# A change to a kernel

A Trainium2 kernel in raw Bass. Each change is traced through the code before it is run; then its result is given, and at the end why.

## The inputs

From the reference program:

~~~python
kernel_name = 'mk_prb_d2_jaxref_r8_7497d0'
~~~

The reference program's inputs, by name, type and shape:

~~~text
L0_attn_x: float32 [1, 2048, 128]
L0_attn_wq: float32 [1024, 128]
L0_attn_w_kv_down: float32 [64, 128]
L0_attn_w_k_up: float32 [1024, 64]
L0_attn_w_v_up: float32 [1024, 64]
L0_attn_wo: float32 [128, 1024]
L0_ffn_weight: float32 [128, 128]
L0_ffn_ln_gamma: float32 [128]
L0_ffn_ln_beta: float32 [128]
L1_attn_q_weight: float32 [128, 16, 8]
L1_attn_v_weight: float32 [128, 16, 8]
L1_attn_out_w: float32 [128, 128]
L1_attn_out_b: float32 [128]
L1_ffn_cn_w1: float32 [128, 128]
L1_ffn_cn_b1: float32 [128]
L1_ffn_cn_w2: float32 [128, 64]
L1_ffn_cn_b2: float32 [64]
L1_ffn_cn_w3: float32 [64, 32]
L1_ffn_cn_b3: float32 [32]
L1_ffn_cn_w4: float32 [32, 1]
L1_ffn_cn_b4: float32 [1]
L1_ffn_gc_w1: float32 [128, 64]
L1_ffn_gc_b1: float32 [64]
L1_ffn_gc_w2: float32 [64, 32]
L1_ffn_gc_b2: float32 [32]
L1_ffn_gc_w3: float32 [32, 1]
L1_ffn_gc_b3: float32 [1]
L1_ffn_adaptive_range: float32 [1]
~~~

## The kernel

This version passes the check below. Parts that the changes do not touch are left out, as marked.

~~~python
from contextlib import ExitStack
import concourse.bass as bass
from concourse import mybir
F32 = mybir.dt.float32
BF16 = mybir.dt.bfloat16
F16 = mybir.dt.float16
I32 = mybir.dt.int32
ALU = mybir.AluOpType
ACT = mybir.ActivationFunctionType
AX = mybir.AxisListType
P = 128
S = 2048
D = 128
H = 16
HD = 64
L = 64
PAIRS = H // 2
CH = 512
NCH = S // CH
NT = S // P
UNITS = sum((4 * c + 4) // 2 for c in range(NCH))
LAG = 3
WORK_BANKS = 3
HIGH_LAG = 2
WB = P + HD
WCOLS = PAIRS * WB
# ... lines 27 to 31 left out
LCOLS = 2 * L + 2
LOW = L + 2
TWIST_SIGNS = (1.0, -1.0, -1.0, 1.0)
# ... lines 35 to 40 stand in the diff
MAXES = len(PIECES)
PER_SLOT = 2
AHEAD = 13
ROPES = 2 * NCH
# ... lines 45 to 56 left out
    first, second, last = [], [], []
# ... lines 58 to 84 left out
BODY = plan(range(START, SLOTS + START), 0, True)
LAST = plan(range(START, SLOTS + START), 0, False)
BEFORE = len(PROLOGUE) + len(in_order(plan(range(START), 0, True)))
FIRST = (len(in_order(BODY)) - BEFORE) % WORK_BANKS
# ... lines 89 to 94 stand in the diff
    with ExitStack() as ctx:
        def sb(name, shape, dt=F32):
            return ctx.enter_context(nc.sbuf_tensor(name, shape, dt))
        def ps(name, shape):
            return ctx.enter_context(nc.psum_tensor(name, shape, F32))
        def sem(name):
            return ctx.enter_context(nc.semaphore(name))
        ST = ps("ST", [P, 3, CH])
        WK = ps("WK", [P, WORK_BANKS, CH])
        OO = ps("OO", [P, 2, CH])
        OU, RS = OO[:, 0, :], OO[:, 1, :]
        X = sb("X", [P, NT, D])
        XN = sb("XN", [P, NT, D])
        ACC = sb("ACC", [P, NT, D])
        XNT = sb("XNT", [P, S])
        XH = sb("XH", [P, S], F16)
        XL = sb("XL", [P, S], F16)
        LT = sb("LT", [P, S], F16)
        LS = sb("LS", [P, NT, LCOLS], F16)
        COS = sb("COS", [P, S])
        SIN = sb("SIN", [P, S])
        WQH = sb("WQH", [P, WCOLS + WB], F16)
        WQL = sb("WQL", [P, WCOLS + WB], F16)
        WKH = sb("WKH", [P, WCOLS + WB], F16)
        WKL = sb("WKL", [P, WCOLS + WB], F16)
        GGH = sb("GGH", [P, PAIRS * D], F16)
        GGL = sb("GGL", [P, PAIRS * D], BF16)
        MA = sb("MA", [P, mats.shape[1]])
        CO = sb("CO", [P, cols.shape[1]])
        RW = sb("RW", [1, rows.shape[1]])
        QS = sb("QS", [P, 2, S], F16)
        QM = sb("QM", [HD + 1, 2, S], F16)
        KK = sb("KK", [P, 2, S], F16)
        KL = sb("KL", [HD + 1, 2, S], F16)
        SG = sb("SG", [P, 4, S], F16)
        PR = sb("PR", [P, PBUF, 2, CH])
        PL = sb("PL", [P, PBUF, 2, CH], F16)
        ON = sb("ON", [P, NT, 2, L])
        OTH = sb("OTH", [P, 2, CH], F16)
        OTL = sb("OTL", [P, 2, CH], F16)
        RL = sb("RL", [P, 2, 4])
        MP = sb("MP", [P, NT, 4])
        NM = sb("NM", [P, NT])
        MT = sb("MT", [4, 2, P], F16)
        ST6 = sb("ST6", [P, NT, 6])
        MV = sb("MV", [P, NT, 2])
        SD = sb("SD", [P, NT])
# ... lines 142 to 150 stand in the diff
        MK = sb("MK", [P, 2, P], BF16)
        EPSC = sb("EPSC", [P, 2])
        WT = sb("WT", [P, 2 * D])
        M1 = sb("M1", [P, 2, D])
        RAW = PR[:, :, :, :].rearrange("p b j n -> p (b j n)")
        WQ = RAW[:, 0:WCOLS]
        WKU = RAW[:, WCOLS:2 * WCOLS]
        WV = ON[0:HD, 0:H // 2, :, :].rearrange("p t j l -> p (t j) l")
        WO = PL[0:HD, :, :, :].bitcast(F32).rearrange("p b j n -> p (b j n)").rearrange("p (h m) -> p h m", h=H)
        Z = XN
        ZT = XNT
        RB = XN[:, :, :].rearrange("p (b t) d -> p b (t d)", b=RB_BUFS)
        RB0 = ACC[:, :, :].rearrange("p (b t) d -> p b (t d)", b=RB_BUFS)
        TW = SG[:, 0:2, :].bitcast(F32).rearrange("p a n -> p (a n)")
        H1 = PR[:, :, 0, :]
        H2 = PR[:, 0:2, 1, :]
        S0 = XN[:, :, :].rearrange("p (c t) d -> p c (t d)", c=NCH)
# ... lines 168 to 174 stand in the diff
        NB = (WK[:, 0, :], WK[:, 1, :], OU, RS)
# ... lines 176 to 200 stand in the diff
        rope_product, rope_swapped = sem("rope_product"), sem("rope_swapped")
        high_ready, low_ready = sem("high_ready"), sem("low_ready")
# ... lines 203 to 211 left out
        rl_ready, acc_ready = sem("rl_ready"), sem("acc_ready")
        x1_stats, x1_std, x1n, x1t, x1t_copied = (sem("x1_stats"), sem("x1_std"), sem("x1n"), sem("x1t"),
                                                  sem("x1t_copied"))
        m1_ready, m1_copied = sem("m1_ready"), sem("m1_copied")
# ... lines 216 to 222 left out
        def first_block(w):
            return w[:, 0:WB]
# ... lines 225 to 228 left out
        def bank_read(kind, a, e, i, back=0):
            if kind == "rope":
                return rope_product, i * (2 * ROPES) + ((e // 2 - back) * (2 * ROPES) + a + 1)
# ... lines 232 to 234 left out
                return mt_copied, i * (2 * NCH) + ((e - 2 * back) * NCH + a + 1)
            chunks = (e // 2 - back) * NCH + a + 1
# ... lines 237 to 253 stand in the diff
                sp.wait_ge(low_ready, i * (2 * NCH) + (n + NCH))
                if pair_:
                    sp.wait_ge(scores_ready, 2 * (i * SLOTS + (slot + 1) * UNITS))
                for at, of in STACKS[slot]:
                    sp.dma_start(QS[at:at + HD // 2, slot, :], SG[of:of + HD // 2, 0, :]).then_inc(stacked[slot], 16)
                    sp.dma_start(QS[HD + at:HD + at + HD // 2, slot, :], SG[of:of + HD // 2, 1, :]).then_inc(stacked[slot], 16)
            def stack_k(slot, i, pair_):
                n = pair_ * (2 * NCH)
                sp.wait_ge(high_ready, i * (2 * NCH) + (n + 2 * NCH))
                for at, of in STACKS[slot]:
                    sp.dma_start(KK[at:at + HD // 2, slot, :], SG[of:of + HD // 2, 2, :]).then_inc(stacked[slot], 16)
                    sp.dma_start(KK[HD + at:HD + at + HD // 2, slot, :], SG[of:of + HD // 2, 2, :]).then_inc(stacked[slot], 16)
# ... lines 266 to 306 left out
            for c in range(NCH):
                sp.wait_ge(y_done, c + 1)
                sp.dma_start(out.rearrange("(t p) d -> p t d", p=P)[:, 4 * c:4 * c + 4, :],
                             X[:, 4 * c:4 * c + 4, :]).then_inc(stored, 16)
            sp.wait_ge(stored, 16 * NCH)
        @block.tensor
        def _(pe):
            def tile_T(src_tile, c, copied, n):
                bank = B4[c]
# ... lines 316 to 340 stand in the diff
                    if h % 8 == 0:
                        pe.wait_ge(zt_copied, h // 8 + 1)
                    q0, n = h % 2 * L, h // 2
                    mm = pe.matmul(GG_BANKS[n // 4][q0:q0 + L, n % 4 * D:(n % 4 + 1) * D], WV[:, h, :], WO[:, h, :],
                                   start=True, stop=True, skip_group_check=True)
# ... lines 346 to 352 stand in the diff
                    for t in range(4):
                        mm = pe.transpose(ZT_BANKS[c][:, t * P:(t + 1) * P], Z[:, 4 * c + t, :], mat(IDENT))
                    mm.then_inc(zt_ready, 1)
            def ffn(c):
                pe.wait_ge(wf_ready, 1)
                pe.wait_ge(gg_used, 2)
                pe.wait_ge(z_ready, 1)
                if c >= 2:
                    pe.wait_ge(acc_ready, c - 1)
                for t in range(4):
                    mm = pe.matmul(FFN_BANKS[c][:, t * P:(t + 1) * P],
# ... lines 364 to 366 left out
            def rope(kind, c, n, block_, swapped=0):
                bank = WK[:, bank_of(n), :]
                cs = slice(c * CH, (c + 1) * CH)
                def w(t):
                    at = block_ * WB + swapped * HD
                    return t[:, at:at + P] if isinstance(block_, int) else t[:, bass.ds(at, P)]
                if kind == 0:
                    pe.matmul(bank, w(WQH), XH[:, cs], start=True, stop=False)
                    pe.matmul(bank, w(WQH), XL[:, cs], start=False, stop=False)
                    mm = pe.matmul(bank, w(WQL), XH[:, cs], start=False, stop=True)
                else:
                    pe.matmul(bank, w(WKH), LT[:, cs], start=True, stop=False)
                    mm = pe.matmul(bank, w(WKL), LT[:, cs], start=False, stop=True)
                mm.then_inc(rope_ready, 1)
# ... lines 381 to 444 left out
            def pair(i, slots, more, before=None):
# ... lines 446 to 469 left out
                for w, (first, second, last) in slots.items():
# ... lines 471 to 489 left out
                    for use in last:
                        work(*use)
            pe.wait_ge(const_ready, 1)
            for n, (kind, a) in enumerate(PROLOGUE):
                if n >= WORK_BANKS:
# ... lines 495 to 518 stand in the diff
                        pe.sem_inc(unit_summed, PBUF)
                        pe.wait_ge(stacked_low[0], STACKED // 2)
                        pe.wait_ge(kl_ready, 1)
                    if SCORES_AFTER <= a < SCORES_AFTER + LAG:
# ... lines 523 to 525 left out
                            pe.wait_ge(mrow_stacked[c % 2], 16)
                        scores(g, 0, 0)
# ... lines 528 to 534 stand in the diff
            pair(PAIRS - 1, LAST, False)
            pe.wait_ge(normed, H * NCH)
            pe.wait_ge(probs_ready, 2 * H * UNITS)
            pe.wait_ge(acc_ready, PAIRS * NCH + NCH)
            def layer_1(n):
                cs = slice(n % NCH * CH, (n % NCH + 1) * CH)
# ... lines 541 to 546 left out
            def layer_2(cyc, p):
                pe.wait_ge(h1_ready, cyc * NCH + 2 * p + 2)
                for j in range(2):
                    mm = pe.matmul(NB[2 * p][64 * j:64 * j + 64, :], mat(CW2, P, 64), H1[:, 2 * p + j, :],
# ... lines 551 to 623 left out
        def _(v):
            chain = [0]
            def link(ins):
                chain[0] += 1
                ins.then_inc(dve, 1)
                v.wait_ge(dve, chain[0])
# ... lines 630 to 717 stand in the diff
                    v.wait_ge(gg_high, q + 1)
                    v.scalar_tensor_tensor(out=GGL[:, at], in0=GG_BANKS[q], scalar=SC[:, 6:7], in1=GGH[:, at],
                                           op0=ALU.mult, op1=ALU.subtract).then_inc(gg_used, 1)
            def add_ffn(c):
                if c == 0:
                    v.wait_ge(low_ready, 2 * NCH)
                v.wait_ge(ffn_ready, c + 1)
                v.scalar_tensor_tensor(out=ACC[:, 4 * c:4 * c + 4, :].rearrange("p t d -> p (t d)"),
                                       in0=FFN_BANKS[c], scalar=SC[:, 5:6],
# ... lines 727 to 733 stand in the diff
                v.tensor_reduce(MP[:, t, k // CH:k // CH + 1], WK[:, bank_of(n), 0:w], AX.X, ALU.max)\
                    .then_inc(piece_done, 1)
            def best_of(c, i, e):
                v.wait_ge(piece_done, (i * (2 * MAXES) + e * MAXES) + max(p for p, d in CHUNK_MAXED.items() if d == c) + 1)
                v.tensor_reduce(NM[:, 4 * c:4 * c + 4], MP[:, 4 * c:4 * c + 4, 0:c + 1], AX.X, ALU.max)\
# ... lines 739 to 794 left out
            def stats(c):
# ... lines 796 to 799 left out
                for t in range(4 * c, 4 * c + 4):
                    last = v.bn_aggr(MV[:, t, :], ST6[:, t, :])
                last.then_inc(x1_stats, 1)
            def pair(i, slots, more):
                for w, (first, second, last) in slots.items():
# ... lines 805 to 809 left out
                    works(last, i)
                    for kind, c, e, _ in first:
                        if kind == "out" and e == 1 and not more and c < NCH - 1:
                            stats(c)
# ... lines 814 to 831 stand in the diff
                        best_of(CHUNK_MAXED[a], 0, 0)
                    if a in between:
# ... lines 834 to 839 stand in the diff
                    mrow_copy(a, n, a)
# ... lines 841 to 847 left out
            for t in range(NT):
                v.tensor_scalar(XN[:, t, :], ACC[:, t, :], MV[:, t, 0:1], RD[:, t:t + 1],
                                ALU.subtract, ALU.mult).then_inc(x1n, 1)
# ... lines 851 to 863 left out
            for cyc in range(CYCLES):
                for c in range(NCH):
# ... lines 866 to 872 left out
                    last = v.tensor_scalar(TW[:, cs], TW[:, cs], TC[:, 1:2], None, ALU.mult)
                link(last)
                for c in range(NCH):
                    cs = slice(c * CH, (c + 1) * CH)
                    v.wait_ge(th_ready, cyc * NCH + c + 1)
                    prod = v.tensor_tensor(TH[:, c, :], TH[:, c, :], TW[:, cs], ALU.mult)
                    if cyc < CYCLES - 1:
                        link(prod)
                        v.tensor_tensor(COS[:, cs], S0[:, c, :], TH[:, c, :], ALU.add).then_inc(cn_out, 1)
                    else:
                        prod.then_inc(cn_out, 1)
            for c in range(NCH):
                v.wait_ge(y_ready, c + 1)
                v.tensor_tensor(X[:, 4 * c:4 * c + 4, :].rearrange("p t d -> p (t d)"),
                                ACC[:, 4 * c:4 * c + 4, :].rearrange("p t d -> p (t d)"),
# ... lines 888 to 908 stand in the diff
                act.activation(SG[:, 2 * kind, c * CH:(c + 1) * CH], rb[:, k % RB_BUFS, :], ACT.Copy).then_inc(high_ready, 1)
            def probs(g, units):
                c, k0 = UNIT[g % UNITS]
                act.wait_ge(unit_summed, units + g + 1)
                for j in range(2):
                    n0 = max(0, k0 + j - 4 * c) * P
                    act.wait_ge(scores_ready, 2 * (units + g) + j + 1)
                    act.activation(PR[:, g % PBUF, j, n0:CH], ST[:, scores_bank(g - LAG, j), n0:CH], ACT.Exp,
                                   scale=SC[:, 0:1]).then_inc(probs_ready, 1)
            def turn_highs(c, n, done):
                act.wait_ge(turned, done)
                act.wait_ge(acc_ready, done + (NCH - 2))
                act.activation(OTH[:, c % 2, :], WK[:, bank_of(n), :], ACT.Copy).then_inc(turn_high, 1)
            def pair(i, slots, more):
                for w, (first, second, last) in slots.items():
                    if more and rope_of_slot(w, HIGH_LAG):
# ... lines 925 to 929 left out
                        high(k, i * ROPES + (pairs * ROPES + k))
# ... lines 931 to 933 left out
                    if w + LAG < SLOTS or more:
# ... lines 935 to 954 stand in the diff
                act.activation(GGH[:, q * CH:(q + 1) * CH], GG_BANKS[q], ACT.Copy, scale=SC[:, 6:7]).then_inc(gg_high, 1)
            act.wait_ge(w_low, 2)
# ... lines 957 to 963 left out
            act.activation(SD[:, :], MV[:, :, 1], ACT.Sqrt, bias=EPSC[:, 0:1]).then_inc(x1_std, 1)
# ... lines 965 to 971 left out
            for cyc in range(CYCLES):
# ... lines 973 to 992 left out
                for c in range(NCH):
# ... lines 994 to 996 left out
                    act.activation(TH[:, c, :], NB[c], ACT.Tanh, bias=TC[:, 10:11], scale=0.5).then_inc(th_ready, 1)
# ... lines 998 to 1012 stand in the diff
            def low(k, n, rb=RB):
                part, cs = rotated(k)
                pool.wait_ge(high_ready, n + 1)
                pool.tensor_tensor(SG[:, part + 1, cs], rb[:, k % RB_BUFS, :], SG[:, part, cs], ALU.subtract)\
# ... lines 1017 to 1041 stand in the diff
                for j in range(2):
                    n0 = max(0, k0 + j - 4 * c) * P
                    pool.wait_ge(probs_ready, 2 * (units + g) + j + 1)
                    pool.tensor_tensor(PL[:, b, j, n0:CH], PR[:, b, j, n0:CH], PH[:, b, j, n0:CH], ALU.subtract)\
# ... lines 1046 to 1059 left out
def causal(transposed):
    import numpy as np
    m = np.triu(np.full((P, P), NEG, np.float32), 1)
    return m.T if transposed else m
# ... lines 1064 to 1069 left out
def kernel(**inputs):
# ... lines 1071 to 1078 left out
    def wide(a):
        a = a if a.ndim == 2 else a[None, :]
        full = np.zeros((P, D), np.float32)
        full[:a.shape[0], :a.shape[1]] = a
        return full
    q1, v1 = (g[f"L1_attn_{n}_weight"].reshape(D, D) for n in "qv")
# ... lines 1085 to 1092 stand in the diff
    vecs = [g[c + "b1"], np.tile(g[c + "b2"], 2), np.tile(g[c + "b3"], 4), np.broadcast_to(g[c + "b4"], (P,)),
            g[z + "b1"], g[z + "b2"], np.broadcast_to(g[z + "b3"], (P,)),
            np.broadcast_to(g["L1_ffn_adaptive_range"], (P,)), np.repeat(TWIST_SIGNS, P // 4),
            g["L0_ffn_ln_gamma"], g["L0_ffn_ln_beta"]]
    cols = np.zeros((P, len(vecs)), np.float32)
    for n, vec in enumerate(vecs):
# ... lines 1099 to 1101 left out
    arrays = dict(
        x=g["L0_attn_x"][0], wqT=interleaved(wq), wkT=interleaved(wk),
        wv=g["L0_attn_w_v_up"], woT=g["L0_attn_wo"].T, mats=np.concatenate([wide(m) for m in mats], 1),
        cols=cols, rows=np.concatenate([g["L1_attn_out_b"], np.ones(P, np.float32)])[None, :],
# ... lines 1106 to 1114 left out
~~~

## The check

Each version is built for the chip and then run in the instruction-level simulator with its race detector on. The run must end, and the outputs must be finite and agree with the reference within bounds. A version can fail by a data race, a semaphore race, a deadlock, NaN or inf, wrong values, a read of memory that it has not written, or a refusal by the build. The simulator fills memory that was never written with NaN and refuses most reads of bytes that still belong to an earlier tile.

## Change 1, to the kernel above

~~~diff
--- before.py
+++ after.py
@@ -35,6 +35,8 @@
 NEG = -1.0e30
 LN_EPS, FFN_EPS, EPS, QB = 1e-5, 1e-3, 1e-5, 128.0
 CYCLES = 3
+EARLY_MATS = 4
+Z_BEFORE = 8
 UNIT = [(c, k) for c in range(NCH) for k in range(0, 4 * c + 4, 2)]
 CHUNK_END = {u: c for u, (c, k) in enumerate(UNIT) if k == 4 * c + 2}
 PIECES = [(t, k, min(CH, (t + 1) * P - k)) for t in range(NT) for k in range(0, (t + 1) * P, CH)]
@@ -89,6 +91,7 @@
 PEELED = plan(range(START), FIRST + len(PROLOGUE), True)
 FFN_AFTER = (13, 15, 17, 19)
 SCORES_AFTER = 21
+COUPLING_AFTER = (20, 21, 23)
 PIECES_BEFORE = (START + AHEAD) * PER_SLOT
 ROWS_BEFORE = sum(kind == "mrow" for kind, *_ in PROLOGUE + in_order(PEELED))
 def build(nc, x, wqT, wkT, wv, woT, mats, cols, rows, cosT, sinT, out):
@@ -142,9 +145,16 @@
         RD = sb("RD", [P, NT])
         RD2 = sb("RD2", [P, NT])
         AM = sb("AM", [P, 6])
+        AMX = sb("AMX", [P, 2])
+        DG = sb("DG", [3, 2, 3])
         AMG = sb("AMG", [P, 6])
         EX = sb("EX", [P, 6])
         IV = sb("IV", [P, 6])
+        ONES = sb("ONES", [P, P])
+        NR = sb("NR", [P, NT])
+        WDH = sb("WDH", [P, P], F16)
+        WDL = sb("WDL", [P, P], F16)
+        IDH = sb("IDH", [P, P], F16)
         SC = sb("SC", [P, 8])
         TC = sb("TC", [P, 16])
         IDB = sb("IDB", [P, P], BF16)
@@ -168,7 +178,8 @@
         H3 = PR[:, 2, 1, :]
         TH = PL[:, :, :, :].bitcast(F32).rearrange("p b j n -> p b (j n)")
         B4 = (ST[:, 0, :], ST[:, 1, :], ST[:, 2, :], WK[:, 2, :])
-        LATS_BANKS = (OU, RS)
+        LAT_BANKS = (ST[:, 0, :], ST[:, 1, :], ST[:, 2, :], RS)
+        LATS_BANKS = tuple(bank.bitcast(F16) for bank in (OU, RS))
         GG_BANKS = (ST[:, 0, :], ST[:, 1, :])
         ZT_BANKS = (ST[:, 0, :], ST[:, 1, :], RS, ST[:, 2, :])
         FFN_BANKS = (OU, RS, OU, RS)
@@ -176,25 +187,29 @@
         PH = PR[:, :, :, :].bitcast(BF16).rearrange("p b j (n two) -> p b j n two", two=2)[:, :, :, :, 1]
         def mat(n, rows_=P, cols_=D):
             return MA[0:rows_, n * D:n * D + cols_]
-        (IDENT, WD2, W_FFN, MASK_QK, MASK_KQ, Q1, Q1T, V1, WO1T, BLK,
+        (IDENT, WD2, MASK_QK, MASK_KQ, W_FFN, Q1, Q1T, V1, WO1T, BLK,
          CW1, CW2, CW3, CW4, GW1, GW2, GW3) = range(17)
         (C_B1, C_B2, C_B3, C_B4, G_B1, G_B2, G_B3, AR, SIGN, GAMMA, BETA) = range(11)
-        x_in, w_in, m_in = sem("x_in"), sem("w_in"), sem("m_in")
+        x_in, w_in = [sem(f"x_in{c}") for c in range(NCH)], sem("w_in")
+        m_in, rest_in = sem("m_in"), sem("rest_in")
         t_in, g_in = sem("t_in"), sem("g_in")
         dve = sem("dve_chain")
         pool = sem("pool_chain")
         var_ready, std_ready = sem("var_ready"), sem("std_ready")
         xn_ready, xnt_ready, xt_copied = sem("xn_ready"), sem("xnt_ready"), sem("xt_copied")
-        split_ready, am_ready, amg_ready = sem("split_ready"), sem("am_ready"), sem("amg_ready")
-        iv_ready, wd_ready, w0_high, w0_ready = sem("iv_ready"), sem("wd_ready"), sem("w0_high"), sem("w0_ready")
+        split_ready, am_ready = sem("split_ready"), sem("am_ready")
+        am_turned, dg_ready, am_spread = sem("am_turned"), sem("dg_ready"), sem("am_spread")
+        rd_ready, var2_ready, std2_ready = sem("rd_ready"), sem("var2_ready"), sem("std2_ready")
+        iv_ready, wd_scaled, wd_high = sem("iv_ready"), sem("wd_scaled"), sem("wd_high")
+        wd_ready, w0_high, w0_ready = sem("wd_ready"), sem("w0_high"), sem("w0_ready")
         latt_ready, latt_high, latt_used = sem("latt_ready"), sem("latt_high"), sem("latt_used")
-        lats_ready, lats_high, lats_used = sem("lats_ready"), sem("lats_high"), sem("lats_used")
+        lats_ready, lats_used = sem("lats_ready"), sem("lats_used")
         gg_ready, gg_scale, gg_high, gg_used = sem("gg_ready"), sem("gg_scale"), sem("gg_high"), sem("gg_used")
-        w_scaled, w_high, w_low = sem("w_scaled"), sem("w_high"), sem("w_low")
+        w_high, w_low = sem("w_high"), sem("w_low")
         const_ready, kl_ready = sem("const_ready"), sem("kl_ready")
         rd2_ready, z_scaled = sem("rd2_ready"), sem("z_scaled")
         z_ready, zt_ready, zt_copied = sem("z_ready"), sem("zt_ready"), sem("zt_copied")
-        zmax_ready, zmaxg_ready, wf_ready = sem("zmax_ready"), sem("zmaxg_ready"), sem("wf_ready")
+        z_scale, z_clipped, wf_ready = sem("z_scale"), sem("z_clipped"), sem("wf_ready")
         ffn_ready = sem("ffn_ready")
         rope_ready, max_ready, mrow_ready = sem("rope_ready"), sem("max_ready"), sem("mrow_ready")
         turned, out_ready = sem("turned"), sem("out_ready")
@@ -237,17 +252,20 @@
             return (turn_low, i * NCH + chunks) if kind == "turn" else (acc_ready, i * NCH + (chunks + NCH))
         @block.sync
         def _(sp):
-            sp.dma_start(X[:, :, :], x.rearrange("(t p) d -> p t d", p=P)).then_inc(x_in, 16)
-            sp.dma_start(MA[:, :], mats).then_inc(m_in, 16)
-            sp.dma_start(CO[:, :], cols).then_inc(m_in, 16)
-            sp.dma_start(RW[:, :], rows).then_inc(m_in, 16)
+            for c in range(NCH):
+                sp.dma_start(X[:, 4 * c:4 * c + 4, :], x.rearrange("(t p) d -> p t d", p=P)[:, 4 * c:4 * c + 4, :])\
+                    .then_inc(x_in[c], 16)
+            sp.dma_start(MA[:, 0:EARLY_MATS * D], mats[:, 0:EARLY_MATS * D]).then_inc(m_in, 16)
             sp.dma_start(WQ[:, :], wqT).then_inc(w_in, 16)
             for half in range(2):
                 sp.dma_start(WKU[half * L:half * L + L, :], wkT).then_inc(w_in, 16)
             sp.dma_start(COS[:, :], cosT).then_inc(t_in, 16)
             sp.dma_start(SIN[:, :], sinT).then_inc(t_in, 16)
+            sp.dma_start(CO[:, :], cols).then_inc(rest_in, 16)
+            sp.dma_start(RW[:, :], rows).then_inc(rest_in, 16)
             sp.dma_start(WV[:, :, :], wv.rearrange("(h d) l -> d h l", d=HD)).then_inc(g_in, 16)
             sp.dma_start(WO[:, :, :], woT.rearrange("(h d) m -> d h m", d=HD)).then_inc(g_in, 16)
+            sp.dma_start(MA[:, EARLY_MATS * D:], mats[:, EARLY_MATS * D:]).then_inc(rest_in, 16)
             def stack_q(slot, i, pair_):
                 n = pair_ * (2 * NCH)
                 sp.wait_ge(high_ready, i * (2 * NCH) + (n + NCH))
@@ -316,25 +334,47 @@
                 for t in range(4):
                     mm = pe.transpose(bank[:, t * P:(t + 1) * P], src_tile(4 * c + t), mat(IDENT))
                 mm.then_inc(n, 1)
-            pe.wait_ge(m_in, 48)
+            pe.wait_ge(m_in, 16)
             for c in range(NCH):
                 pe.wait_ge(xn_ready, 4 * c + 4)
                 tile_T(lambda t: XN[:, t, :], c, None, xnt_ready)
-            pe.matmul(RS[:, 0:D], mat(V1), mat(Q1), start=True, stop=True).then_inc(m1_ready, 1)
-            pe.wait_ge(wd_ready, 1)
-            for c in range(NCH):
-                pe.wait_ge(xt_copied, c + 1)
-                pe.matmul(B4[c], WT[:, 0:P], XNT[:, c * CH:(c + 1) * CH], start=True, stop=True).then_inc(latt_ready, 1)
-            pe.wait_ge(m1_copied, 1)
-            pe.matmul(RS[:, 0:D], M1[:, 0, :], mat(WO1T), start=True, stop=True).then_inc(m1_ready, 1)
+            def turn_maxima(k, n):
+                pe.wait_ge(am_ready, k + 1)
+                pe.transpose(OU[0:n, 0:P], AM[:, 3 * k:3 * k + n], mat(IDENT)).then_inc(am_turned, 1)
+            def spread_maxima(k, n):
+                pe.wait_ge(dg_ready, k + 1)
+                mm = pe.matmul(OU[:, P:P + n], ONES[0:n, :], DG[0:n, k, 0:n], start=True, stop=True,
+                               skip_group_check=True)
+                if k:
+                    mm = pe.matmul(OU[:, P + n:P + n + 1], ONES[:, :], AM[:, 5:6], start=True, stop=True,
+                                   skip_group_check=True)
+                mm.then_inc(am_spread, 1)
+            turn_maxima(0, 3)
+            spread_maxima(0, 3)
+            def latent(c):
+                pe.wait_ge(wd_ready, 1)
+                pe.wait_ge(split_ready, c + 1)
+                cs = slice(c * CH, (c + 1) * CH)
+                pe.matmul(LAT_BANKS[c], WDH[:, :], XH[:, cs], start=True, stop=False)
+                pe.matmul(LAT_BANKS[c], WDH[:, :], XL[:, cs], start=False, stop=False)
+                pe.matmul(LAT_BANKS[c], WDL[:, :], XH[:, cs], start=False, stop=True).then_inc(latt_ready, 1)
             def latent_by_token():
-                pe.wait_ge(m1_copied, 3)
+                pe.wait_ge(latt_used, NCH)
                 for g in range(2):
                     for t in range(8):
-                        mm = pe.matmul(LATS_BANKS[g][:, t * L:(t + 1) * L],
-                                       XNT[:, (8 * g + t) * P:(8 * g + t + 1) * P], WT[:, 0:L],
-                                       start=True, stop=True, skip_group_check=True)
+                        mm = pe.transpose(LATS_BANKS[g][:, t * P:(t + 1) * P], LT[:, (8 * g + t) * P:(8 * g + t + 1) * P],
+                                          IDH[:, :])
                     mm.then_inc(lats_ready, 1)
+            def coupling(k):
+                if k == 0:
+                    pe.wait_ge(rest_in, 48)
+                    pe.wait_ge(gg_used, 2)
+                    pe.wait_ge(acc_ready, NCH)
+                    pe.matmul(RS[:, 0:D], mat(V1), mat(Q1), start=True, stop=True).then_inc(m1_ready, 1)
+                else:
+                    pe.wait_ge(m1_copied, k)
+                    lhs, rhs = ((M1[:, 0, :], mat(WO1T)), (mat(Q1T), M1[:, 1, :]))[k - 1]
+                    pe.matmul(RS[:, 0:D], lhs, rhs, start=True, stop=True).then_inc(m1_ready, 1)
             def latent_to_model():
                 pe.wait_ge(g_in, 32)
                 for h in range(H):
@@ -346,7 +386,7 @@
                     if h % 8 == 7:
                         mm.then_inc(gg_ready, 1)
             def ffn_transposes():
-                pe.wait_ge(z_scaled, 1)
+                pe.wait_ge(z_scaled, NT)
                 pe.wait_ge(lats_used, 2)
                 pe.wait_ge(latt_used, NCH)
                 for c in range(NCH):
@@ -495,24 +535,31 @@
                     was, b = PROLOGUE[n - WORK_BANKS]
                     pe.wait_ge({"rope": rope_product, "max": piece_done, "mrow": mt_copied}[was], b + 1)
                 if kind == "rope":
-                    if n == 0:
-                        pe.wait_ge(w0_ready, 2)
+                    kind_, c = divmod(a // 2, NCH)
+                    pe.wait_ge(w0_ready, kind_ + 1)
                     if bank_of(n + FIRST) == 2:
-                        pe.wait_ge(latt_used, NCH)
-                    pe.wait_ge(split_ready, a // 2 % NCH + 1)
-                    rope(a // (2 * NCH), a // 2 % NCH, n + FIRST, 0, a % 2)
-                    if a == NCH:
-                        pe.wait_ge(m1_copied, 2)
-                        pe.matmul(RS[:, 0:D], mat(Q1T), M1[:, 1, :], start=True, stop=True).then_inc(m1_ready, 1)
-                    if a == 2 * NCH - 1:
+                        pe.wait_ge(xt_copied, NCH)
+                    if kind_:
+                        pe.wait_ge(latt_used, c + 1)
+                    else:
+                        pe.wait_ge(split_ready, c + 1)
+                    rope(kind_, c, n + FIRST, 0, a % 2)
+                    if not kind_ and a % 2:
+                        latent(c)
+                    if a == 2 * ROPES - 1:
                         latent_by_token()
-                    if a == 2 * ROPES - 1:
                         ffn_transposes()
                         latent_to_model()
                 elif kind == "max":
                     if a == 0:
                         pe.wait_ge(stacked[0], STACKED)
                     max_piece(a, n + FIRST, 0)
+                    if a == 0:
+                        turn_maxima(1, 2)
+                    if a == 1:
+                        spread_maxima(1, 2)
+                    if a in COUPLING_AFTER:
+                        coupling(COUPLING_AFTER.index(a))
                     if a in FFN_AFTER:
                         ffn(FFN_AFTER.index(a))
                     if a == SCORES_AFTER:
@@ -528,7 +575,7 @@
                         scores(g, 1, 0)
                 else:
                     mrow(a, n + FIRST, 0, 0)
-            pe.wait_ge(acc_ready, NCH)
+            pe.wait_ge(m1_copied, 3)
             pair(0, PEELED, True, before=[(kind, a, 0) for kind, a in PROLOGUE])
             with pe.Fori(0, PAIRS - 1) as i:
                 pair(i, BODY, True)
@@ -630,88 +677,109 @@
             v.memset(EPSC[:, 0:1], LN_EPS)
             v.memset(EPSC[:, 1:2], FFN_EPS)
             v.memset(LS[:, :, L:LOW], 1.0)
+            v.memset(ONES[:, :], 1.0)
             for w in (WQH, WQL, WKH, WKL):
                 v.memset(w[:, WCOLS:WCOLS + WB], 0.0)
             link(v.memset(AM[:, :], 0.0))
-            v.wait_ge(x_in, 16)
-            for t in range(NT):
-                last = v.bn_stats(ST6[:, t, :], X[:, t, :])
-            link(last)
-            for t in range(NT):
-                last = v.bn_aggr(MV[:, t, :], ST6[:, t, :])
-            last.then_inc(var_ready, 1)
-            v.wait_ge(std_ready, 1)
-            link(v.reciprocal(RD[:, :], SD[:, :]))
-            for t in range(NT):
-                v.tensor_scalar(XN[:, t, :], X[:, t, :], MV[:, t, 0:1], RD[:, t:t + 1],
-                                ALU.subtract, ALU.mult).then_inc(xn_ready, 1)
+            def reciprocal_std(c):
+                ts = slice(4 * c, 4 * c + 4)
+                v.wait_ge(std_ready, c + 1)
+                link(v.reciprocal(RD[:, ts], SD[:, ts]))
+                v.scalar_tensor_tensor(out=NR[:, ts], in0=MV[:, ts, 0], scalar=-1.0, in1=RD[:, ts],
+                                       op0=ALU.mult, op1=ALU.mult).then_inc(rd_ready, 1)
+            for c in range(NCH):
+                v.wait_ge(x_in[c], 16)
+                for t in range(4 * c, 4 * c + 4):
+                    last = v.bn_stats(ST6[:, t, :], X[:, t, :])
+                link(last)
+                for t in range(4 * c, 4 * c + 4):
+                    last = v.bn_aggr(MV[:, t, :], ST6[:, t, :])
+                last.then_inc(var_ready, 1)
+                if c:
+                    reciprocal_std(c - 1)
+            reciprocal_std(NCH - 1)
             link(v.tensor_tensor(RD2[:, :], MV[:, :, 1], RD[:, :], ALU.mult))
-            v.tensor_tensor(RD2[:, :], RD2[:, :], RD[:, :], ALU.mult).then_inc(var_ready, 1)
-            v.wait_ge(m_in, 48)
+            v.tensor_tensor(RD2[:, :], RD2[:, :], RD[:, :], ALU.mult).then_inc(var2_ready, 1)
+            v.wait_ge(m_in, 16)
             v.tensor_reduce(AM[:, 1:2], mat(WD2), AX.X, ALU.max, apply_absolute_value=True)
+            v.tensor_copy(IDH[:, :], mat(IDENT))
+            v.tensor_copy(IDB[:, :], mat(IDENT))
+            v.tensor_copy(MK[:, 0, :], mat(MASK_QK))
+            v.tensor_copy(MK[:, 1, :], mat(MASK_KQ)).then_inc(const_ready, 1)
+            def split(c):
+                cs = slice(c * CH, (c + 1) * CH)
+                v.wait_ge(xt_copied, c + 1)
+                v.tensor_tensor(XL[:, cs], XNT[:, cs], XH[:, cs], ALU.subtract).then_inc(split_ready, 1)
+            split(0)
+            v.wait_ge(std2_ready, 1)
+            v.reciprocal(RD2[:, :], SD[:, :]).then_inc(rd2_ready, 1)
             v.wait_ge(w_in, 48)
             v.tensor_reduce(AM[:, 0:1], WQ[:, :], AX.X, ALU.max, apply_absolute_value=True)
             v.tensor_reduce(AM[:, 2:3], WKU[:, :], AX.X, ALU.max, apply_absolute_value=True).then_inc(am_ready, 1)
-            v.wait_ge(std_ready, 2)
-            v.reciprocal(RD2[:, :], SD[:, :]).then_inc(rd2_ready, 1)
-            v.tensor_copy(IDB[:, :], mat(IDENT))
-            v.tensor_copy(MK[:, 0, :], mat(MASK_QK))
-            v.tensor_copy(MK[:, 1, :], mat(MASK_KQ)).then_inc(const_ready, 1)
+            def maxima(k, n):
+                v.wait_ge(am_turned, k + 1)
+                link(v.tensor_reduce(AMX[0:n, k:k + 1], OU[0:n, 0:P], AX.X, ALU.max))
+                v.tensor_scalar(DG[0:n, k, 0:n], MA[0:n, 0:n], AMX[0:n, k:k + 1], None, ALU.mult).then_inc(dg_ready, 1)
             def powers_of_two(a, b):
-                link(v.tensor_scalar(AMG[:, a:b], AMG[:, a:b], 1e-30, None, ALU.max))
                 link(v.tensor_scalar(EX[:, a:b].bitcast(I32), AMG[:, a:b].bitcast(I32), 0x7F800000, None,
                                      ALU.bitwise_and))
                 return v.reciprocal(IV[:, a:b], EX[:, a:b])
-            v.wait_ge(amg_ready, 1)
+            maxima(0, 3)
+            split(1)
+            v.wait_ge(am_spread, 1)
+            link(v.tensor_scalar(AMG[:, 0:3], OU[:, P:P + 3], 1e-30, None, ALU.max))
             powers_of_two(0, 3).then_inc(iv_ready, 1)
             v.wait_ge(iv_ready, 1)
-            v.tensor_scalar(WT[:, 0:P], mat(WD2), IV[:, 1:2], None, ALU.mult).then_inc(wd_ready, 1)
-            v.wait_ge(m1_ready, 1)
-            v.tensor_tensor(M1[:, 0, :], RS[:, 0:D], mat(BLK), ALU.mult).then_inc(m1_copied, 1)
-            for c in range(NCH):
-                cs = slice(c * CH, (c + 1) * CH)
-                v.wait_ge(xt_copied, c + 1)
-                v.tensor_tensor(XL[:, cs], XNT[:, cs], XH[:, cs], ALU.subtract).then_inc(split_ready, 1)
-            for k, (raw, hi, lo) in enumerate(((WQ, WQH, WQL), (WKU, WKH, WKL))):
+            v.tensor_scalar(WT[:, 0:P], mat(WD2), IV[:, 1:2], None, ALU.mult).then_inc(wd_scaled, 1)
+            split(2)
+            def first_low(k):
+                raw, hi, lo = ((WQ, WQH, WQL), (WKU, WKH, WKL))[k]
                 v.wait_ge(w0_high, k + 1)
                 v.scalar_tensor_tensor(out=first_block(lo), in0=first_block(raw), scalar=IV[:, 2 * k:2 * k + 1],
                                        in1=first_block(hi), op0=ALU.mult, op1=ALU.subtract).then_inc(w0_ready, 1)
-            for c in range(NCH):
+            first_low(0)
+            v.wait_ge(wd_high, 1)
+            v.tensor_tensor(WDL[:, :], WT[:, 0:P], WDH[:, :], ALU.subtract).then_inc(wd_ready, 1)
+            split(3)
+            first_low(1)
+            def latent_low(c):
                 cs = slice(c * CH, (c + 1) * CH)
                 v.wait_ge(latt_high, c + 1)
-                v.tensor_tensor(LT[L:P, cs], B4[c][L:P, :], LT[L:P, cs], ALU.subtract).then_inc(latt_used, 1)
-            v.wait_ge(m1_ready, 2)
-            v.tensor_copy(M1[:, 1, :], RS[:, 0:D]).then_inc(m1_copied, 1)
-            link(v.tensor_scalar(SC[:, 1:2], EX[:, 0:1], EX[:, 1:2], HD ** -0.5, ALU.mult, ALU.mult))
-            v.tensor_scalar(SC[:, 0:1], SC[:, 1:2], EX[:, 2:3], None, ALU.mult)
-            def z_part_1():
+                v.tensor_tensor(LT[L:P, cs], LAT_BANKS[c][L:P, :], LT[L:P, cs], ALU.subtract).then_inc(latt_used, 1)
+            def coupling(k):
+                v.wait_ge(m1_ready, k + 1)
+                if k == 0:
+                    v.tensor_tensor(M1[:, 0, :], RS[:, 0:D], mat(BLK), ALU.mult).then_inc(m1_copied, 1)
+                else:
+                    v.tensor_copy(M1[:, 2 - k, :], RS[:, 0:D]).then_inc(m1_copied, 1)
+            def other_maxima():
                 v.wait_ge(zt_copied, NCH)
-                v.tensor_reduce(AM[:, 0:1], ZT[:, :], AX.X, ALU.max, apply_absolute_value=True)\
-                    .then_inc(zmax_ready, 1)
-            def z_part_2():
-                v.wait_ge(zmaxg_ready, 1)
-                link(v.reciprocal(SC[:, 2:3], AMG[:, 0:1]))
-                link(v.tensor_scalar(SC[:, 2:3], SC[:, 2:3], QB, None, ALU.mult))
-                link(v.tensor_scalar(ZT[:, :], ZT[:, :], SC[:, 2:3], QB - EPS, ALU.mult, ALU.min))
-                v.tensor_scalar(ZT[:, :], ZT[:, :], EPS - QB, None, ALU.max).then_inc(z_ready, 1)
-            def other_weights():
-                v.wait_ge(g_in, 32)
-                v.tensor_reduce(AM[0:HD, 3:4], WV[:, :, :], AX.XY, ALU.max, apply_absolute_value=True)
-                v.tensor_reduce(AM[0:HD, 4:5], WO[:, :, :], AX.XY, ALU.max, apply_absolute_value=True)
+                v.tensor_reduce(AM[:, 3:4], ZT[:, :], AX.X, ALU.max, apply_absolute_value=True)
+                for q in range(2):
+                    v.wait_ge(gg_ready, q + 1)
+                    last = v.tensor_reduce(AMX[:, q:q + 1], GG_BANKS[q], AX.X, ALU.max, apply_absolute_value=True)
+                link(last)
+                v.tensor_reduce(AM[:, 4:5], AMX[:, 0:2], AX.X, ALU.max)
+                v.wait_ge(rest_in, 48)
                 v.tensor_reduce(AM[:, 5:6], mat(W_FFN), AX.X, ALU.add, apply_absolute_value=True).then_inc(am_ready, 1)
             def scales():
-                v.wait_ge(amg_ready, 3)
-                link(powers_of_two(3, 5))
-                v.tensor_scalar(SC[:, 6:7], IV[:, 3:4], IV[:, 4:5], None, ALU.mult).then_inc(gg_scale, 1)
+                v.wait_ge(am_spread, 2)
+                link(v.tensor_scalar(AMG[:, 3:6], OU[:, P:P + 3], 1e-30, None, ALU.max))
+                link(powers_of_two(4, 5))
+                link(v.tensor_scalar(SC[:, 6:7], IV[:, 4:5], 1.0, None, ALU.mult))
+                v.reciprocal(SC[:, 2:3], AMG[:, 3:4]).then_inc(gg_scale, 1)
                 v.wait_ge(gg_scale, 1)
-                link(v.tensor_scalar(SC[:, 7:8], EX[:, 1:2], EX[:, 3:4], EX[:, 4:5], ALU.mult, ALU.mult))
+                v.tensor_scalar(SC[:, 2:3], SC[:, 2:3], QB, None, ALU.mult).then_inc(z_scale, 1)
+                v.tensor_scalar(SC[:, 7:8], EX[:, 1:2], EX[:, 4:5], None, ALU.mult)
+                link(v.tensor_scalar(SC[:, 1:2], EX[:, 0:1], EX[:, 1:2], HD ** -0.5, ALU.mult, ALU.mult))
+                v.tensor_scalar(SC[:, 0:1], SC[:, 1:2], EX[:, 2:3], None, ALU.mult)
                 link(v.tensor_scalar(SC[:, 3:4], AMG[:, 5:6], 1.0 / (D * D), None, ALU.mult))
                 link(v.tensor_scalar(SC[:, 4:5], SC[:, 3:4], EPS, None, ALU.add))
                 link(v.reciprocal(SC[:, 4:5], SC[:, 4:5]))
                 link(v.tensor_scalar(WT[:, P:2 * P], mat(W_FFN), SC[:, 4:5], 1.0, ALU.mult, ALU.min))
                 link(v.tensor_scalar(WT[:, P:2 * P], WT[:, P:2 * P], -1.0, 12582912.0, ALU.max, ALU.add))
                 v.tensor_scalar(WT[:, P:2 * P], WT[:, P:2 * P], -12582912.0, None, ALU.add).then_inc(wf_ready, 1)
-                link(v.tensor_scalar(SC[:, 5:6], AMG[:, 0:1], SC[:, 3:4], 1.0 / QB, ALU.mult, ALU.mult))
+                link(v.tensor_scalar(SC[:, 5:6], AMG[:, 3:4], SC[:, 3:4], 1.0 / QB, ALU.mult, ALU.mult))
             def gg_lows():
                 for q in range(2):
                     at = slice(q * CH, (q + 1) * CH)
@@ -727,7 +795,7 @@
                                        in1=X[:, 4 * c:4 * c + 4, :].rearrange("p t d -> p (t d)"),
                                        op0=ALU.mult, op1=ALU.add).then_inc(acc_ready, 1)
             v.wait_ge(t_in, 32)
-            between = {2: z_part_2, 5: scales, 9: gg_lows}
+            between = {0: lambda: maxima(1, 2), 1: scales, 5: gg_lows}
             def max_of(p, n, h):
                 t, k, w = PIECES[p]
                 v.wait_ge(max_ready, h * MAXES + p + 1)
@@ -814,18 +882,10 @@
             for n, (kind, a) in enumerate(PROLOGUE, FIRST):
                 if kind == "rope":
                     rotate(a // 2, a, a % 2, bank_of(n), a // 2, RB0)
-                    if a == NCH + 1:
-                        v.wait_ge(m1_ready, 3)
-                        v.tensor_copy(M1[:, 0, :], RS[:, 0:D]).then_inc(m1_copied, 1)
+                    if a < 2 * NCH and a % 2:
+                        latent_low(a // 2)
                     if a == 2 * ROPES - 1:
-                        other_weights()
-                        z_part_1()
-                    if a == 3 * NCH - 1:
-                        for g in range(2):
-                            v.wait_ge(lats_high, g + 1)
-                            v.tensor_tensor(LS[:, 8 * g:8 * g + 8, LOW:LOW + L],
-                                            LATS_BANKS[g][:, :].rearrange("p (t l) -> p t l", l=L),
-                                            LS[:, 8 * g:8 * g + 8, 0:L], ALU.subtract).then_inc(lats_used, 1)
+                        other_maxima()
                 elif kind == "max":
                     max_of(a, n, 0)
                     if CHUNK_MAXED.get(a):
@@ -834,6 +894,8 @@
                         between[a]()
                     if a - 2 in FFN_AFTER:
                         add_ffn(FFN_AFTER.index(a - 2))
+                    if a - 1 in COUPLING_AFTER:
+                        coupling(COUPLING_AFTER.index(a - 1))
                 else:
                     if a == 2:
                         v.wait_ge(mrow_stacked[0], 16)
@@ -888,21 +950,48 @@
                                 B4[c], ALU.add).then_inc(y_done, 1)
         @block.scalar
         def _(act):
-            act.wait_ge(var_ready, 1)
-            act.activation(SD[:, :], MV[:, :, 1], ACT.Sqrt, bias=EPSC[:, 0:1]).then_inc(std_ready, 1)
-            act.wait_ge(var_ready, 2)
-            act.activation(SD[:, :], RD2[:, :], ACT.Sqrt, bias=EPSC[:, 1:2]).then_inc(std_ready, 1)
-            for c in range(NCH):
+            def standard(c):
+                ts = slice(4 * c, 4 * c + 4)
+                act.wait_ge(var_ready, c + 1)
+                act.activation(SD[:, ts], MV[:, ts, 1], ACT.Sqrt, bias=EPSC[:, 0:1]).then_inc(std_ready, 1)
+            def normalised(c):
+                act.wait_ge(rd_ready, c + 1)
+                for t in range(4 * c, 4 * c + 4):
+                    act.activation(XN[:, t, :], X[:, t, :], ACT.Identity, bias=NR[:, t:t + 1], scale=RD[:, t:t + 1])\
+                        .then_inc(xn_ready, 1)
+            def transposed_copies(c):
                 act.wait_ge(xnt_ready, c + 1)
                 act.activation(XNT[:, c * CH:(c + 1) * CH], B4[c], ACT.Copy)
                 act.activation(XH[:, c * CH:(c + 1) * CH], B4[c], ACT.Copy).then_inc(xt_copied, 1)
+            def ffn_normalised(a, b):
+                act.wait_ge(rd2_ready, 1)
+                act.wait_ge(xnt_ready, NCH)
+                for t in range(a, b):
+                    act.activation(Z[:, t, :], XN[:, t, :], ACT.Copy, scale=RD2[:, t:t + 1]).then_inc(z_scaled, 1)
+            standard(0)
+            standard(1)
+            normalised(0)
+            standard(2)
+            normalised(1)
+            standard(3)
+            transposed_copies(0)
+            normalised(2)
+            transposed_copies(1)
+            normalised(3)
+            act.wait_ge(var2_ready, 1)
+            act.wait_ge(rd_ready, NCH)
+            act.activation(SD[:, :], RD2[:, :], ACT.Sqrt, bias=EPSC[:, 1:2]).then_inc(std2_ready, 1)
+            transposed_copies(2)
+            transposed_copies(3)
+            ffn_normalised(0, Z_BEFORE)
             act.wait_ge(iv_ready, 1)
-            for k, (raw, hi) in enumerate(((WQ, WQH), (WKU, WKH))):
-                act.activation(first_block(hi), first_block(raw), ACT.Copy, scale=IV[:, 2 * k:2 * k + 1])\
-                    .then_inc(w0_high, 1)
-            for c in range(NCH):
+            act.activation(first_block(WQH), first_block(WQ), ACT.Copy, scale=IV[:, 0:1]).then_inc(w0_high, 1)
+            act.wait_ge(wd_scaled, 1)
+            act.activation(WDH[:, :], WT[:, 0:P], ACT.Copy).then_inc(wd_high, 1)
+            act.activation(first_block(WKH), first_block(WKU), ACT.Copy, scale=IV[:, 2:3]).then_inc(w0_high, 1)
+            def latent_high(c):
                 act.wait_ge(latt_ready, c + 1)
-                act.activation(LT[:, c * CH:(c + 1) * CH], B4[c], ACT.Copy).then_inc(latt_high, 1)
+                act.activation(LT[:, c * CH:(c + 1) * CH], LAT_BANKS[c], ACT.Copy).then_inc(latt_high, 1)
             def high(k, n, rb=RB):
                 kind, c = divmod(k, NCH)
                 act.wait_ge(rope_product, n * 2 + 2)
@@ -935,20 +1024,22 @@
                         probs(w + LAG, i * SLOTS)
             for k in range(2 * NCH):
                 high(k, k, RB0)
-                if k == NCH:
-                    for g in range(2):
-                        act.wait_ge(lats_ready, g + 1)
-                        act.activation(LS[:, 8 * g:8 * g + 8, 0:L],
-                                       LATS_BANKS[g][:, :].rearrange("p (t l) -> p t l", l=L), ACT.Copy)\
-                            .then_inc(lats_high, 1)
-            act.wait_ge(split_ready, NCH)
+                if k < NCH:
+                    latent_high(k)
+                if k == 0:
+                    ffn_normalised(Z_BEFORE, NT)
+            for g in range(2):
+                act.wait_ge(lats_ready, g + 1)
+                tiles = LATS_BANKS[g][:, :].rearrange("p (t n) -> p t n", n=P)
+                act.activation(LS[:, 8 * g:8 * g + 8, 0:L], tiles[:, :, 0:L], ACT.Copy)
+                act.activation(LS[:, 8 * g:8 * g + 8, LOW:LOW + L], tiles[:, :, L:P], ACT.Copy).then_inc(lats_used, 1)
+            act.wait_ge(rest_in, 48)
             for c in range(NCH):
                 act.wait_ge(zt_ready, c + 1)
                 act.activation(ZT[:, c * CH:(c + 1) * CH], ZT_BANKS[c], ACT.Identity, bias=CO[:, BETA:BETA + 1],
                                scale=CO[:, GAMMA:GAMMA + 1]).then_inc(zt_copied, 1)
             for k, (raw, hi) in enumerate(((WQ, WQH), (WKU, WKH))):
-                act.wait_ge(w_scaled, k + 1)
-                act.activation(hi[:, WB:WCOLS], raw[:, WB:WCOLS], ACT.Copy).then_inc(w_high, 1)
+                act.activation(hi[:, WB:WCOLS], raw[:, WB:WCOLS], ACT.Copy, scale=IV[:, 2 * k:2 * k + 1]).then_inc(w_high, 1)
             act.wait_ge(gg_scale, 1)
             for q in range(2):
                 act.wait_ge(gg_ready, q + 1)
@@ -998,15 +1089,6 @@
         @block.gpsimd
         def _(pool):
             pool.memset(KL[HD:HD + 1, :, :], MSHIFT).then_inc(kl_ready, 1)
-            pool.wait_ge(kl_ready, 1)
-            pool.wait_ge(am_ready, 1)
-            pool.partition_all_reduce(AMG[:, 0:3], AM[:, 0:3], P, bass.bass_isa.ReduceOp.max).then_inc(amg_ready, 1)
-            pool.wait_ge(amg_ready, 1)
-            pool.wait_ge(rd2_ready, 1)
-            pool.wait_ge(xnt_ready, NCH)
-            for t in range(NT):
-                last = pool.tensor_scalar(Z[:, t, :], XN[:, t, :], RD2[:, t:t + 1], None, ALU.mult)
-            last.then_inc(z_scaled, 1)
             def rotated(k):
                 kind, c = divmod(k, NCH)
                 return 2 * kind, slice(c * CH, (c + 1) * CH)
@@ -1017,25 +1099,14 @@
                     .then_inc(low_ready, 1)
             for k in range(2 * NCH):
                 low(k, k, RB0)
-            def scale_weights(k):
-                raw = (WQ, WKU)[k]
-                pool.tensor_scalar(raw[:, WB:WCOLS], raw[:, WB:WCOLS], IV[:, 2 * k:2 * k + 1], None, ALU.mult)\
-                    .then_inc(w_scaled, 1)
-            pool.wait_ge(low_ready, 2 * NCH)
-            pool.wait_ge(am_ready, 2)
-            pool.partition_all_reduce(AMG[:, 3:5], AM[:, 3:5], P, bass.bass_isa.ReduceOp.max).then_inc(amg_ready, 1)
-            pool.partition_all_reduce(AMG[:, 5:6], AM[:, 5:6], P, bass.bass_isa.ReduceOp.add).then_inc(amg_ready, 1)
-            pool.wait_ge(amg_ready, 3)
-            scale_weights(0)
-            pool.wait_ge(w_scaled, 1)
-            pool.wait_ge(zmax_ready, 1)
-            pool.partition_all_reduce(AMG[:, 0:1], AM[:, 0:1], P, bass.bass_isa.ReduceOp.max)\
-                .then_inc(zmaxg_ready, 1)
-            pool.wait_ge(zmaxg_ready, 1)
-            scale_weights(1)
             for k, (raw, hi, lo) in enumerate(((WQ, WQH, WQL), (WKU, WKH, WKL))):
                 pool.wait_ge(w_high, k + 1)
-                pool.tensor_tensor(lo[:, WB:WCOLS], raw[:, WB:WCOLS], hi[:, WB:WCOLS], ALU.subtract).then_inc(w_low, 1)
+                pool.scalar_tensor_tensor(out=lo[:, WB:WCOLS], in0=raw[:, WB:WCOLS], scalar=IV[:, 2 * k:2 * k + 1],
+                                          in1=hi[:, WB:WCOLS], op0=ALU.mult, op1=ALU.subtract).then_inc(w_low, 1)
+            pool.wait_ge(z_scale, 1)
+            pool.tensor_scalar(ZT[:, :], ZT[:, :], SC[:, 2:3], QB - EPS, ALU.mult, ALU.min).then_inc(z_clipped, 1)
+            pool.wait_ge(z_clipped, 1)
+            pool.tensor_scalar(ZT[:, :], ZT[:, :], EPS - QB, None, ALU.max).then_inc(z_ready, 1)
             def low_of(g, units):
                 c, k0 = UNIT[g % UNITS]
                 b = g % PBUF
@@ -1085,8 +1156,8 @@
     wd = g["L0_attn_w_kv_down"].T
     blocks = np.kron(np.eye(H, dtype=np.float32), np.full((D // H, D // H), (D // H) ** -0.5, np.float32))
     c, z = "L1_ffn_cn_", "L1_ffn_gc_"
-    mats = [np.eye(P, dtype=np.float32), np.concatenate([wd, wd], 1), g["L0_ffn_weight"],
-            causal(False), causal(True),
+    mats = [np.eye(P, dtype=np.float32), np.concatenate([wd, wd], 1), causal(False), causal(True),
+            g["L0_ffn_weight"],
             q1, q1.T, v1, g["L1_attn_out_w"].T, blocks,
             g[c + "w1"], g[c + "w2"], np.concatenate([g[c + "w3"]] * 2), np.broadcast_to(np.concatenate([g[c + "w4"]] * 4), (P, P)),
             g[z + "w1"], g[z + "w2"], np.broadcast_to(g[z + "w3"], (32, P))]
~~~

### Trace

1. The diff, hunk by hunk.
- Constants: EARLY_MATS = 4, Z_BEFORE = 8, COUPLING_AFTER = (20, 21, 23).
- SBUF: adds AMX, DG, ONES, NR, WDH, WDL, IDH.
- Banks: LAT_BANKS = ST 0..2 and RS; LATS_BANKS = OU, RS viewed as F16.
- `mats` indices 2..4 reordered, with the host list; semaphores replaced (x_in per chunk, rest_in, am_turned, dg_ready, am_spread, wd_*, z_*).
- sync: x in four DMAs; MA in two.
- tensor: maxima by transpose and ones-matmul in OU; latents in F16; tokens by transposing LT; `coupling` moved to the max pieces.
- vector: statistics per chunk, splits interleaved, `other_maxima`, `scales` at piece 1, `gg_lows` at 5, `coupling` at a - 1.
- scalar: normalisation, Z, LS copies. gpsimd: all-reduces removed, ZT clipping added.

2. Input waits. m_in now counts one DMA, and its waits ask for 16. rest_in counts CO, RW and the rest of MA, 48, and its three printed waits ask for 48. The early four matrices are IDENT, WD2, MASK_QK and MASK_KQ, matching the host order. W_FFN is index 4 and is read after rest_in. Each x_in[c] has one DMA and a wait of 16. These close.

3. First maxima. AM[:,0:3] is finished before am_ready = 1. PE transposes it into OU[0:3,0:128]; DVE reduces to AMX[0:3,0:1], links, and writes DG = identity × AMX. ONES[0:3,:] against DG[0:3,0,0:3] gives [128,3] at OU[:,128:131], and DVE reads it after am_spread ≥ 1. ONES was memset before the link that precedes this work, and am_ready and dg_ready carry that to PE. Do two `start=True` matmuls in OU spoil data at k = 1? The Trainium skill's PSUM page says the first flag clears bits, not data, and neither output accumulates afterwards. Closed.

4. Latents. Could `latent(c)` overwrite a bank still being copied? ST 0..2 hold transposes; `latent` waits split_ready c + 1, which follows xt_copied c + 1, which follows both ACT reads. RS has no earlier printed use. For WK bank 2, rope waits `xt_copied, NCH`. After rope a = 1, PE issues latent(0); DVE's rotate finishes rope_product 2 before latent_low(0); ACT runs high(0), then latent_high(0). No circle there.

5. LS. Eight F16 transposes of 128 columns fill 8 × 128 × 2 = 2048 bytes, one bank. The columns come out as 64 high and 64 low; ACT copies both to LS[...,0:64] and LS[...,66:130]. LT is complete after latt_used 4. Closed.

6. Second maxima. `other_maxima` runs at the last rope and needs zt_copied 4 and gg_ready 2, both available after PE's `ffn_transposes` and `latent_to_model`, issued behind that rope. Then am_ready = 2. PE at piece 0 transposes AM[:,3:5]; DVE at piece 0 produces dg_ready 2; PE after piece 1 spreads; DVE at piece 1 runs `scales`. Each DVE wait is met by PE work behind the same or an earlier piece, so this handshake advances. AMG 3, 4 and 5 receive the z maximum, the GG maximum and the weight sum, as `scales` reads them.

7. SC[:,0:1] is now written late, after gg_scale. Can ACT `probs` read it early? Scores start after piece 21. PE's bank wait on piece_done for an earlier piece, well past piece 1, puts `scales` before scores_ready. That would close the access.

8. FFN. PE issues ffn(0..3) after pieces 13, 15, 17 and 19. DVE calls `if a - 2 in FFN_AFTER: add_ffn(...)`, so add_ffn(0..3) follow max_of at pieces 15, 17, 19 and 21. Each raises acc_ready by one. PE's ffn(2) at 17 needs acc_ready ≥ 1, given at DVE piece 15; ffn(3) at 19 needs ≥ 2, given at piece 17. Both are reachable.

9. Coupling. PE does `max_piece(20, ...)`, then `coupling(0)`, whose waits include `pe.wait_ge(acc_ready, NCH)`, with NCH = 2048 / 512 = 4. Is the fourth increment available without further PE work? After DVE piece 19, acc_ready is 3. Piece 20 gives 20 - 2 = 18, not in FFN_AFTER. The fourth comes from add_ffn(3) in DVE's piece 21, after `max_of(21, n, 0)`.

10. max_of(21) opens with `v.wait_ge(max_ready, h * MAXES + p + 1)`, which is 22 with h = 0. PE's pieces 0..20 supply 21. The increment inside max_piece is in left-out lines, but one per piece is fixed by the consumer's p + 1 count. The 22nd needs PE's piece 21, queued behind coupling(0). PE waits for acc_ready 4, DVE for max_ready 22: a circle.

11. Can another acc_ready increment break it? The later users count `chunks + NCH`, so exactly four belong to the prologue, and the old PE wait for NCH stood just before `pair(0, ...)`. Output accumulation happens after the prologue. Could interleaved mrow entries change the order? The printed loops walk one PROLOGUE on both engines, and the p + 1 waits require ascending pieces. PIECES_BEFORE is (START + 13) × 2, at least 26 with START nonnegative, so pieces 20 and 21 belong to the prologue. The circle stands.

12. Remaining places. DVE's coupling(0) at piece 21 comes after add_ffn(3), so it cannot help. RS would otherwise be safe, since waiting for acc_ready 4 protects ffn(3)'s result. On gpsimd, ZT clipping waits z_scale and chains the second pass through z_clipped; ffn waits z_ready. `pool.scalar_tensor_tensor` reads and writes SBUF only; whether this builder accepts it on that engine the Trainium skill does not say, a small doubt.

13. Ranking: no earlier race or unwritten read was found in the printed setup, and the wait circle at pieces 20 and 21 holds on every schedule. The forecast is a deadlock, with PE in coupling(0) and DVE in max_of(21).

Verdict before the run: it deadlocks (chance of passing: 4 in 100).

### Result

The version was refused by the build.

~~~text
ValueError: I-6952: Engine Pool is invalid for TensorScalarPtr instruction. Must be DVE. A scalar_tensor_tensor runs only on the Vector engine (DVE), and the compiler refuses the program. Use nc.vector.scalar_tensor_tensor
  line 1183, in kernel: build(nc, **args)
  line 1089, in build: @block.gpsimd
  line 1104, in _: pool.scalar_tensor_tensor(out=lo[:, WB:WCOLS], in0=raw[:, WB:WCOLS], scalar=IV[:, 2 * k:2 * k + 1],
~~~

## Trying a fix

The build stops at line 1104: `pool.scalar_tensor_tensor` becomes a TensorScalarPtr instruction, which only DVE may run. Step 12 held this as a small doubt. The change folded the weight scaling into that subtraction when it removed `scale_weights`. The repair must still form raw × `IV` - hi on Pool: a `tensor_scalar` in place after `w_high`, when ACT has read raw, then the old `tensor_tensor` behind a wait. Pool ran both forms before, so DVE's order stays. No other printed Pool call has this form. The circle of steps 9 to 11 is the second fault: `coupling(0)` after piece 20 needs `add_ffn(3)`, which DVE runs after `max_of(21)`. `COUPLING_AFTER` must start at 21, with its second entry at 22.

~~~diff
--- before.py
+++ after.py
@@ -92,5 +92,5 @@
 FFN_AFTER = (13, 15, 17, 19)
 SCORES_AFTER = 21
-COUPLING_AFTER = (20, 21, 23)
+COUPLING_AFTER = (21, 22, 23)
 PIECES_BEFORE = (START + AHEAD) * PER_SLOT
 ROWS_BEFORE = sum(kind == "mrow" for kind, *_ in PROLOGUE + in_order(PEELED))
@@ -206,5 +206,5 @@
         lats_ready, lats_used = sem("lats_ready"), sem("lats_used")
         gg_ready, gg_scale, gg_high, gg_used = sem("gg_ready"), sem("gg_scale"), sem("gg_high"), sem("gg_used")
-        w_high, w_low = sem("w_high"), sem("w_low")
+        w_scaled, w_high, w_low = sem("w_scaled"), sem("w_high"), sem("w_low")
         const_ready, kl_ready = sem("const_ready"), sem("kl_ready")
         rd2_ready, z_scaled = sem("rd2_ready"), sem("z_scaled")
@@ -1102,6 +1102,8 @@
             for k, (raw, hi, lo) in enumerate(((WQ, WQH, WQL), (WKU, WKH, WKL))):
                 pool.wait_ge(w_high, k + 1)
-                pool.scalar_tensor_tensor(out=lo[:, WB:WCOLS], in0=raw[:, WB:WCOLS], scalar=IV[:, 2 * k:2 * k + 1],
-                                          in1=hi[:, WB:WCOLS], op0=ALU.mult, op1=ALU.subtract).then_inc(w_low, 1)
+                pool.tensor_scalar(raw[:, WB:WCOLS], raw[:, WB:WCOLS], IV[:, 2 * k:2 * k + 1], None, ALU.mult)\
+                    .then_inc(w_scaled, 1)
+                pool.wait_ge(w_scaled, k + 1)
+                pool.tensor_tensor(lo[:, WB:WCOLS], raw[:, WB:WCOLS], hi[:, WB:WCOLS], ALU.subtract).then_inc(w_low, 1)
             pool.wait_ge(z_scale, 1)
             pool.tensor_scalar(ZT[:, :], ZT[:, :], SC[:, 2:3], QB - EPS, ALU.mult, ALU.min).then_inc(z_clipped, 1)
~~~

For these weights Pool now uses only forms that the passing kernel used, and `w_scaled` counts one per weight. ACT's read of raw precedes the write in place. Coupling 0, 1 and 2 follow PE pieces 21, 22 and 23, and DVE answers at 22, 23 and 24, so each wait has its producer in front. One more semaphore is taken. The main doubt is a race or value error that the refused build hid in the large rewrite of the setup. Chance of passing: 69 in 100.

The patched version failed with a data race.

~~~text
RaceCondition: Serialization hazard (Pool instruction with Q7 core 0 writing SBUF partitions 64-79 then Pool instruction with Q7 core 4 writing SBUF partitions 64-79): the earlier instruction is Pool instruction #5 and engine Pool is only synchronized with Pool instructions through #4 when the current instruction issues; two Q7 cores both reading, or both writing, the same 16 SBUF partitions at the same time can corrupt data and hang the Pool engine (seen on trn2 hardware). Make the Pool engine wait for the earlier instruction's completion before it issues the current one.
Earlier instruction:
I-6934 :  PL Memset out=[dt.float16@KL_set+262144:[[4096, 1], [1, 4096]]] mode=Const constant=26624  update:S[kl_ready]++1
Current instruction:
[cut]
~~~

### A second try, on top of the first

The run shows that the Pool opcode fault is gone: the build passed. Whether the wait circle is closed is not yet shown, since the checker stopped on another fault that the refusal had hidden. The earlier instruction, I-6934, is the memset of `KL[HD:HD + 1, :, :]`; counted from its start partition 64, Q7 core 0 writes in the group 64-79. The current instruction is cut; it is likely the first `low`, whose operands start at partition 0, so that core 4 writes 64-79. `high_ready` orders ACT before `low`, not the memset. The change removed `pool.wait_ge(kl_ready, 1)` together with the all-reduce that followed it. The repair chosen here makes Pool wait for the memset before any later Pool compute instruction, as the message puts it, so the wait returns directly behind the memset. No other printed Pool operand starts past partition 0.

~~~diff
--- before.py
+++ after.py
@@ -1090,4 +1090,5 @@
         def _(pool):
             pool.memset(KL[HD:HD + 1, :, :], MSHIFT).then_inc(kl_ready, 1)
+            pool.wait_ge(kl_ready, 1)
             def rotated(k):
                 kind, c = divmod(k, NCH)
~~~

The memset waits on nothing and raises `kl_ready` to 1, so the restored wait always ends and orders every later Pool instruction behind it. PE's own wait on `kl_ready` asks for the same count and is unaffected. No circle is added. The remaining risk lies in hazards or value errors elsewhere in the rewritten setup, since the checker stopped at an early Pool instruction. Chance of passing: 72 in 100.

The patched version passed the check.

The run confirms the three repairs together; none was tested alone, and the patched version was not run on a chip. The patch cures the faults and gives up the fused scale and subtraction on Pool. The circle was never reported by a run; it rests on the printed lines and on one `max_ready` increment per piece, which is in left-out lines. The race message's second instruction is cut, so the first `low` is an inference. "The repair must still form raw × `IV` - hi on Pool" is too strict: the message itself offers `nc.vector.scalar_tensor_tensor`. "`COUPLING_AFTER` must start at 21" is too narrow: a later start also puts PE's piece 21 before `coupling(0)`.

## Why change 1 failed

The message states the rule that decides the build: the fused multiply and subtract belongs to the Vector engine. The call is refused while `build` traces the gpsimd block, so no wait is exercised. Before the change Pool used two instructions that it is allowed, with the scale applied in place first; the same fused form in `first_low` is legal because it is on `v`.

The first try's run bore out a second rule. Pool instructions in order are not a barrier between Q7 cores. The cores are counted from the operand's start partition, so two instructions with different starts can put two cores on the same 16 partitions. Before the change, Pool waited for its own memset of `KL` ahead of the first all-reduce, which protected everything after it. PE's wait on `kl_ready` orders PE, not Pool. This hazard is real on trn2.

On a chip. The build refuses this version, so no program exists and nothing reaches a chip.

The trace in hindsight. Step 12 met the refused line and let it go as "a small doubt". It checked only that the operands lie in SBUF. Step 13 then ranked the wait circle first without weighing a build refusal, which precedes every wait. The printed code gave a cue, not a proof: the other printed `scalar_tensor_tensor` calls are on `v`, and the removed Pool code used `tensor_scalar` and `tensor_tensor`.

Step 1 recorded "gpsimd: all-reduces removed" but not the `kl_ready` wait that went with them. Step 13 found no earlier race in the printed setup, yet the memset at partition 64 stood there, and no printed Pool wait behind it was for that memset.

The patched version does not have the circle of steps 9 to 11: PE issues piece 21 before the wait for the fourth `acc_ready`.

Step 7's conclusion is not contradicted: the patched version leaves the late write of `SC[:, 0:1]` unchanged, and it passed with the race detector on.

To carry over. When a change fuses or removes Pool operations, check first that each new instruction is allowed on Pool: in this build `scalar_tensor_tensor` belongs to the Vector engine only, and the refusal comes ahead of any deadlock. Then check what each removed Pool wait ordered, above all between operands with different start partitions.
